# A change to a kernel

A Trainium2 kernel in Tile for eight cores. Each change is traced through the code before it is run; then its result is given, and at the end why.

## The inputs

From the reference program:

~~~python
kernel_name = 'mk_conv_seq_d1_conv_nchw128_3ff15c'
_drawn_inputs = setup_float32
def setup_float32(seed: int = 0):
    np.random.seed(seed)
    _w = jnp.asarray
    def _rec_inputs():
        import jax
        import jax.numpy as jnp
        _gk = jax.random.key(0)
        x = -9.26e-05 + 0.9999 * jax.random.normal(jax.random.fold_in(_gk, 1), (8, 128, 192, 192), jnp.float32)
        return x
    x = _rec_inputs()
    def _L0_conv_setup():
        import jax, jax.numpy as jnp
        import numpy as np
        DN = ('NCHW', 'OIHW', 'NCHW')
        def fake_quant(x, bits):
            qmax = float(2 ** (bits - 1) - 1)
            scale = jnp.maximum(jnp.max(jnp.abs(x)) / qmax, 1e-08)
            q = jnp.clip(jnp.round(x / scale), -qmax - 1.0, qmax) * scale
            return x + jax.lax.stop_gradient(q - x)
        def qconv(x, w, b, groups, pad):
            xq = fake_quant(x, 8)
            wq = fake_quant(w, 4)
            y = jax.lax.conv_general_dilated(xq, wq, window_strides=(1, 1), padding=[(pad, pad), (pad, pad)], feature_group_count=groups, dimension_numbers=DN)
            return y + b[None, :, None, None]
        key = jax.random.key(0)
        ks = jax.random.split(key, 9)
        B, C, H, W = (8, 128, 192, 192)
        x = jax.random.normal(ks[0], (B, C, H, W), dtype=jnp.float32)
        s3 = 1.0 / np.sqrt(9.0)
        s1 = 1.0 / np.sqrt(float(C))
        w1 = jax.random.uniform(ks[1], (C, 1, 3, 3), jnp.float32, -s3, s3)
        b1 = jax.random.uniform(ks[2], (C,), jnp.float32, -s3, s3)
        p1 = jax.random.uniform(ks[3], (C, C, 1, 1), jnp.float32, -s1, s1)
        pb1 = jax.random.uniform(ks[4], (C,), jnp.float32, -s1, s1)
        w2 = jax.random.uniform(ks[5], (C, 1, 3, 3), jnp.float32, -s3, s3)
        b2 = jax.random.uniform(ks[6], (C,), jnp.float32, -s3, s3)
        p2 = jax.random.uniform(ks[7], (C, C, 1, 1), jnp.float32, -s1, s1)
        pb2 = jax.random.uniform(ks[8], (C,), jnp.float32, -s1, s1)
        return {'x': x, 'w1': w1, 'b1': b1, 'p1': p1, 'pb1': pb1, 'w2': w2, 'b2': b2, 'p2': p2, 'pb2': pb2}
    _L0_conv_all = _L0_conv_setup()
    _L0_conv_in = {k: v for k, v in _L0_conv_all.items() if k in ('w1', 'b1', 'p1', 'pb1', 'w2', 'b2', 'p2', 'pb2', )}
    del _L0_conv_all
    return {
        "x": x,
        "L0_conv_w1": _L0_conv_in["w1"],
        "L0_conv_b1": _L0_conv_in["b1"],
        "L0_conv_p1": _L0_conv_in["p1"],
        "L0_conv_pb1": _L0_conv_in["pb1"],
        "L0_conv_w2": _L0_conv_in["w2"],
        "L0_conv_b2": _L0_conv_in["b2"],
        "L0_conv_p2": _L0_conv_in["p2"],
        "L0_conv_pb2": _L0_conv_in["pb2"],
    }
def setup_float32(seed=0):
    import zlib
    import numpy as np
    out = dict(_drawn_inputs(seed))
    spreads = {}
    factors = {'L0_conv_b1': 3.1, 'L0_conv_pb1': 7.097}
    for name, (base, spread) in spreads.items():
        noise = np.random.default_rng([zlib.crc32(name.encode()), seed]).standard_normal(out[name].shape)
        drawn = base * np.exp(spread * noise) if base else spread * noise
        out[name] = jnp.asarray(drawn.astype(out[name].dtype))
    for name, factor in factors.items():
        out[name] = (out[name] * factor).astype(out[name].dtype)
    return out
def setup_inputs():
    return {k: jnp.asarray(v).astype(jnp.bfloat16) for k, v in setup_float32(0).items()}
~~~

## The kernel

This version passes the check below. Lines that stand in the diff are not repeated here, as marked.

~~~python
# ... lines 1 to 5 stand in the diff
AX = mybir.AxisListType
F16, F32, BF16 = DT.float16, DT.float32, DT.bfloat16
GROUP = [list(range(8))]
OFF = 1536.0
MAGIC = 12582912.0
# ... lines 11 to 30 stand in the diff
        for i, nm in enumerate(("L0_conv_w1", "L0_conv_w2")):
            S.dma_start(out=wn[:, i, :], in_=ins[nm][:, :, :, :].rearrange("c o h w -> c (o h w)"))
        for i, nm in enumerate(("L0_conv_p1", "L0_conv_p2")):
# ... lines 34 to 91 stand in the diff
                        for dx in range(3):
                            tap = 3 * (dyy - rho) + dx
# ... lines 94 to 193 stand in the diff
                            for g in range(4):
                                for c in range(2):
                                    o = (16 * c + dyy) * PITCH + 64 * j + dx + 1
                                    rhs = wt[32 * g : 32 * g + 32, o : o + 16 * PITCH].rearrange(
# ... lines 198 to 204 stand in the diff
                                        stop=(n == 11),
# ... lines 206 to 227 stand in the diff
                    rx[:, 0:1],
                    OFF,
                    ALU.mult,
                    ALU.add,
                )
                if j == 0:
                    if s > 0:
# ... lines 235 to 271 stand in the diff
                        stop=(g == 3),
                        tile_position=(32 * t, 0),
                        skip_group_check=True,
                    )
            return ps
# ... lines 277 to 305 stand in the diff
                    for r in range(2):
                        eng.tensor_scalar(
                            o[:, r],
                            Y[s][j][:, 2 * c + r, :].rearrange("p (k w) -> p k w", w=64),
                            q2[:, 0:1],
                            OFF,
                            ALU.mult,
                            ALU.add,
                        )
                if s < NS - 1:
                    eng.tensor_scalar(
# ... lines 317 to 350 stand in the diff
~~~

## The check

Each version is built for the chip and then run in the instruction-level simulator with its race detector on. The run must end, and the outputs must be finite and agree with the reference within bounds. A version can fail by a data race, a semaphore race, a deadlock, NaN or inf, wrong values, a read of memory that it has not written, or a refusal by the build. The simulator fills memory that was never written with NaN and refuses most reads of bytes that still belong to an earlier tile. Tile gives a tile its slot at its first write; tiles of one tag take their slots in the order in which the code first writes them, while other ready work may be reordered; a deadlock over slots is found when the kernel is built.

## Change 1, to the kernel above

~~~diff
--- before.py
+++ after.py
@@ -1,5 +1,9 @@
+from contextlib import ExitStack
+import concourse.bass_isa as bass_isa
+from concourse.kernels.custom_comms.operand import get_peer_info
+from concourse.libnrt import ArmIdentity
+from concourse.masks import make_identity
 from concourse import mybir
-from concourse.masks import make_identity
 DT = mybir.dt
 ALU = mybir.AluOpType
 AF = mybir.ActivationFunctionType
@@ -11,20 +15,55 @@
 PITCH = 194
 NS = 6
 WIN = 36 * PITCH
+ROP = bass_isa.ReduceOp.max
 def input_shard_spec():
     return {"x": (("core_a", "core_b", "hbm"), None, None, None)}
+def unit_schedule():
+    slabs = [(r, s) for s in range(NS) for r in range(1, 8)]
+    free = [("init", w, ("w", w)) for w in range(2)]
+    order, owner = [], {}
+    own = 0
+    while own < NS or slabs:
+        if own < NS:
+            order.append(("own", own))
+            free.append(("comp", own, ("y", own)))
+            free.append(("own", own, ("x", own)))
+            own += 1
+        for _ in range(2):
+            if slabs:
+                u = slabs.pop(0)
+                ev = free.pop(0)
+                owner[u] = (ev[:2], ev[2])
+                order.append(("rem", u))
+                free.append(("rem", u, ev[2]))
+    return order, owner
 def kernel(tc, ins, outs):
     nc = tc.nc
     V, S, G, PE = nc.vector, nc.scalar, nc.gpsimd, nc.tensor
     x, out = ins["x"], outs[0]
-    from contextlib import ExitStack
     with ExitStack() as es:
         xp = es.enter_context(tc.sbuf_pool(name="xp", bufs=1))
         yp = es.enter_context(tc.sbuf_pool(name="yp", bufs=1))
+        wpool = es.enter_context(tc.sbuf_pool(name="wp", bufs=1))
+        tp = es.enter_context(tc.sbuf_pool(name="tp", bufs=2))
         cp = es.enter_context(tc.sbuf_pool(name="cp", bufs=1))
-        pp = es.enter_context(tc.psum_pool(name="pp", bufs=4))
+        pp = es.enter_context(tc.psum_pool(name="pp", bufs=2))
         xb = [xp.tile([128, 6144], BF16, name=f"x{s}") for s in range(NS)]
         Y = [[yp.tile([128, 4, 512], F16, name=f"y{s}_{j}") for j in range(3)] for s in range(NS)]
+        wins = [wpool.tile([128, WIN], F16, name=f"win{i}") for i in range(2)]
+        got = [cp.tile([1, 8, 1], F32, name=f"got{i}") for i in range(4)]
+        ysh = [Y[s][j][:] for s in range(NS) for j in range(3)]
+        order, owner = unit_schedule()
+        units = sorted(owner, key=lambda u: (u[1], u[0]))
+        cc = es.enter_context(
+            tc.collective(
+                replica_groups=GROUP,
+                shared_outs=[g[:] for g in got] + [t[:] for t in xb] + ysh + [t[:] for t in wins],
+                sems=5 + len(units),
+            )
+        )
+        credit = cc.sems[4]
+        arrival = {u: cc.sems[5 + i] for i, u in enumerate(units)}
         wn = cp.tile([128, 2, 9], BF16, name="wn")
         pn = cp.tile([128, 2, 128], BF16, name="pn")
         bn = cp.tile([128, 4], BF16, name="bn")
@@ -34,58 +73,88 @@
             S.dma_start(out=pn[:, i, :], in_=ins[nm][:, :, :, :].rearrange("c i h w -> c (i h w)"))
         for i, nm in enumerate(("L0_conv_b1", "L0_conv_pb1", "L0_conv_b2", "L0_conv_pb2")):
             S.dma_start(out=bn[:, i : i + 1], in_=ins[nm][:].rearrange("(c o) -> c o", o=1))
-        for s in range(NS):
-            n = 2 if s < NS - 1 else 4
-            w = 32 // n
-            for h in range(n):
-                nc.sync.dma_start(
-                    out=xb[s][:, h * w * 192 : (h + 1) * w * 192],
-                    in_=x[0, :, 32 * s + h * w : 32 * s + (h + 1) * w, :].rearrange("c h w -> c (h w)"),
-                )
+        xflat = x[0, :, :, :].rearrange("c h w -> c (h w)")
+        pieces = [(s, j * 2048, 2048) for s in range(NS) for j in range(3)]
+        pieces[-1:] = [(NS - 1, 4096, 1024), (NS - 1, 5120, 1024)]
+        for s, o, w in pieces:
+            nc.sync.dma_start(out=xb[s][:, o : o + w], in_=xflat[:, 6144 * s + o : 6144 * s + o + w])
+        ctr = [0]
+        def sc(w=1):
+            ctr[0] += 1
+            return cp.tile([128, w], F32, name=f"sc{ctr[0]}")
+        acc = cp.tile([128, 2048], F16, name="acc")
+        def fold(a, n, to):
+            while n > to:
+                n //= 2
+                V.tensor_tensor(a[:, 0:n], a[:, 0:n], a[:, n : 2 * n], ALU.max)
+        def allmax(i, src, width):
+            loc, par, one = sc(), sc(), cp.tile([1, 1], F32, name=f"one{i}")
+            fold(src, width, 256)
+            V.tensor_reduce(loc[:], src[:, 0:256], AX.X, ALU.max)
+            G.partition_all_reduce(par[:], loc[:], 128, ROP)
+            cc.remote_dma_broadcast_einops(got[i][:], par[0:1, :], remote_sem=cc.sems[i], repeat="R p f -> S p R f")
+            cc.wait_inc(cc.sems[i], 16, acquire=[got[i][:]])
+            V.tensor_reduce(one[:], got[i][:].rearrange("p r f -> p (r f)"), AX.X, ALU.max)
+            res = sc()
+            G.partition_broadcast(res[:], one[:])
+            return res
+        accb = acc[:, 0:512].bitcast(BF16)
+        for n, (s, o, w) in enumerate(pieces):
+            j, q = o // 2048, o % 2048
+            t = Y[s][j][:].rearrange("p a b -> p (a b)")[:, q : q + w]
+            src = xb[s][:, o : o + w]
+            if j < 2:
+                S.activation(t.bitcast(BF16), src, AF.Abs)
+            else:
+                V.tensor_scalar(t.bitcast(DT.uint16), src.bitcast(DT.uint16), 0x7FFF, None, ALU.bitwise_and)
+            tb = t.bitcast(BF16)
+            if n == 0:
+                fold(tb, w, 1024)
+                V.tensor_tensor(accb, tb[:, 0:512], tb[:, 512:1024], ALU.max)
+            else:
+                fold(tb, w, 512)
+                V.tensor_tensor(accb, accb, tb[:, 0:512], ALU.max)
         ident = cp.tile([128, 128], F16, name="ident")
         make_identity(nc, ident[:])
-        sel = cp.tile([128, 4, 4, 32], F16, name="sel")
+        sel = cp.tile([128, 4, 4, 32], BF16, name="sel")
         for t in range(4):
             G.tensor_copy(sel[:, :, t, :], ident[:].rearrange("p (g c) -> p g c", g=4))
         i32 = cp.tile([128, 32], F16, name="i32")
         G.tensor_tensor(i32[:], ident[:, 0:32], ident[:, 32:64], ALU.add)
         G.tensor_tensor(i32[:], i32[:], ident[:, 64:96], ALU.add)
         G.tensor_tensor(i32[:], i32[:], ident[:, 96:128], ALU.add)
+        D = [cp.tile([128, 12, 64], F16, name=f"D{i}") for i in range(2)]
+        for i in range(2):
+            G.memset(D[i][:], 0.0)
+        grids = [wt[:, 0 : 34 * PITCH].rearrange("p (r c) -> p r c", c=PITCH) for wt in wins]
+        for wt, v in zip(wins, grids):
+            G.memset(v[:, :, 0:2], OFF)
+            G.memset(wt[:, 34 * PITCH : 34 * PITCH + 2], OFF)
+        G.memset(wins[0][:, 0:PITCH], OFF)
         mx = cp.tile([128, 8], F32, name="mx")
         mxa = cp.tile([128, 8], F32, name="mxa")
         for i in range(2):
             V.tensor_reduce(mx[:, 2 * i : 2 * i + 1], wn[:, i, :], AX.X, ALU.max, apply_absolute_value=True)
             V.tensor_reduce(mx[:, 2 * i + 1 : 2 * i + 2], pn[:, i, :], AX.X, ALU.max, apply_absolute_value=True)
         V.tensor_reduce(mx[:, 4:8], bn[:].rearrange("p (a b) -> p a b", b=1), AX.X, ALU.max, apply_absolute_value=True)
-        import concourse.bass_isa as bass_isa
-        ROP = bass_isa.ReduceOp.max
         G.partition_all_reduce(mxa[:], mx[:], 128, ROP)
-        sw = cp.tile([128, 4], F32, name="sw")
+        sw, rsw = sc(4), sc(4)
         V.tensor_scalar(sw[:], mxa[:, 0:4], 1.0 / 7.0, 1e-8, ALU.mult, ALU.max)
-        rsw = cp.tile([128, 4], F32, name="rsw")
         V.reciprocal(rsw[:], sw[:])
         wf = cp.tile([128, 128], F32, name="wf")
         wq = cp.tile([128, 2, 9], F32, name="wq")
         pq = cp.tile([128, 2, 128], F16, name="pq")
         bw = cp.tile([128, 4], BF16, name="bw")
-        p_sum = cp.tile([128, 2], F32, name="psum_p")
-        D = [cp.tile([128, 12, 64], F16, name=f"D{i}") for i in range(2)]
         Ds = [cp.tile([128, 12, 64], F16, name=f"Ds{i}") for i in range(2)]
         Wp = [cp.tile([128, 4, 128], F16, name=f"Wp{i}") for i in range(2)]
         Wps = cp.tile([128, 4, 128], F16, name="Wps")
         bL = cp.tile([128, 4, 4], F32, name="bL")
-        wsum = cp.tile([128, 2], F32, name="wsum")
+        wsum, psm = sc(2), sc(2)
         prep = cp.tile([128, 4, 4, 32], F16, name="prep")
         for i in range(2):
             V.tensor_scalar(wf[:, 0:9], wn[:, i, :], rsw[:, 2 * i : 2 * i + 1], MAGIC, ALU.mult, ALU.add)
             V.tensor_scalar(wq[:, i, :], wf[:, 0:9], MAGIC, None, ALU.subtract)
             V.tensor_reduce(wsum[:, i : i + 1], wq[:, i, :], AX.X, ALU.add)
-            V.tensor_scalar(wf[:], pn[:, i, :], rsw[:, 2 * i + 1 : 2 * i + 2], MAGIC, ALU.mult, ALU.add)
-            V.tensor_scalar(pq[:, i, :], wf[:], MAGIC, None, ALU.subtract)
-            V.tensor_reduce(p_sum[:, i : i + 1], pq[:, i, :], AX.X, ALU.add)
-            V.tensor_copy(bw[:, 2 * i : 2 * i + 1], bn[:, 2 * i : 2 * i + 1])
-            V.tensor_copy(bw[:, 2 * i + 1 : 2 * i + 2], wsum[:, i : i + 1])
-            G.memset(D[i][:], 0.0)
             for dyy in range(4):
                 for rho in range(2):
                     if 0 <= dyy - rho <= 2:
@@ -94,100 +163,75 @@
                             G.tensor_scalar(
                                 D[i][:, 3 * dyy + dx, 32 * rho : 32 * rho + 32], i32[:], wq[:, i, tap : tap + 1], None, ALU.mult
                             )
-            pw_ps = pp.tile([128, 2, 512], F32, name="ps")
+            V.tensor_scalar(wf[:], pn[:, i, :], rsw[:, 2 * i + 1 : 2 * i + 2], MAGIC, ALU.mult, ALU.add)
+            V.tensor_scalar(pq[:, i, :], wf[:], MAGIC, None, ALU.subtract)
+            V.tensor_reduce(psm[:, i : i + 1], pq[:, i, :], AX.X, ALU.add)
+            G.tensor_copy(bw[:, 2 * i : 2 * i + 1], bn[:, 2 * i : 2 * i + 1])
+            G.tensor_copy(bw[:, 2 * i + 1 : 2 * i + 2], wsum[:, i : i + 1])
             for t in range(4):
-                V.tensor_copy(prep[:, :, t, :], pq[:, i, :].rearrange("p (g c) -> p g c", g=4))
+                G.tensor_copy(prep[:, :, t, :], pq[:, i, :].rearrange("p (g c) -> p g c", g=4))
+            ps = pp.tile([128, 4, 512], F32, name="ps")
             for g in range(4):
                 PE.matmul(
-                    pw_ps[:, 0, 128 * g : 128 * g + 128],
+                    ps[:, 0, 128 * g : 128 * g + 128],
                     prep[:, g, :, :].rearrange("p t c -> p (t c)"),
                     ident[:],
                     start=True,
                     stop=True,
                 )
-            V.tensor_copy(Wp[i][:], pw_ps[:, 0, :].rearrange("p (g c) -> p g c", g=4))
-        bwh = cp.tile([128, 4], F16, name="bwh")
-        V.tensor_copy(bwh[:], bw[:])
-        selb = cp.tile([128, 512], BF16, name="selb")
-        V.tensor_copy(selb[:], sel[:].rearrange("p g t c -> p (g t c)"))
-        bl_ps = pp.tile([128, 2, 512], F32, name="ps")
+            S.activation(Wp[i][:].rearrange("p g c -> p (g c)"), ps[:, 0, :], AF.Identity, bias=0.0)
+        ps = pp.tile([128, 4, 512], F32, name="ps")
         for g in range(4):
-            PE.matmul(bl_ps[:, 0, 4 * g : 4 * g + 4], selb[:, 128 * g : 128 * g + 128], bw[:], start=True, stop=True)
-        V.tensor_copy(bL[:], bl_ps[:, 0, 0:16].rearrange("p (g c) -> p g c", g=4))
-        ctr = [0]
-        def sc(w=1):
-            ctr[0] += 1
-            return cp.tile([128, w], F32, name=f"sc{ctr[0]}")
-        def pow2_floor(dst, src, eng):
-            V.tensor_scalar(dst.bitcast(DT.uint32), src.bitcast(DT.uint32), 0x7F800000, None, ALU.bitwise_and)
-        def allmax(i, src, width):
-            loc, par, got, one = sc(), sc(), cp.tile([1, 8, 1], F32, name=f"got{i}"), cp.tile([1, 1], F32, name=f"one{i}")
-            w = width
-            while w > 256:
-                w //= 2
-                V.tensor_tensor(src[:, 0:w], src[:, 0:w], src[:, w : 2 * w], ALU.max)
-            V.tensor_reduce(loc[:], src[:, 0:w], AX.X, ALU.max)
-            G.partition_all_reduce(par[:], loc[:], 128, ROP)
-            with tc.collective(replica_groups=GROUP, shared_outs=[got[:]], sems=1) as cc:
-                cc.remote_dma_broadcast_einops(got[:], par[0:1, :], remote_sem=cc.sems[0], repeat="R p f -> S p R f")
-                cc.wait_inc(cc.sems[0], 16, acquire=[got[:]])
-            V.tensor_reduce(one[:], got[:].rearrange("p r f -> p (r f)"), AX.X, ALU.max)
-            G.partition_broadcast(loc[:], one[:])
-            return loc
-        acc = cp.tile([128, 2048], F16, name="acc")
-        accb = acc[:].bitcast(BF16)
-        first = True
-        for s in range(NS):
-            for j in range(3):
-                t = Y[s][j][:].rearrange("p a b -> p (a b)")
-                src = xb[s][:, 2048 * j : 2048 * j + 2048]
-                if j == 1:
-                    S.activation(t.bitcast(BF16), src, AF.Abs)
-                else:
-                    V.tensor_scalar(t.bitcast(DT.uint16), src.bitcast(DT.uint16), 0x7FFF, None, ALU.bitwise_and)
-                if first:
-                    V.tensor_copy(accb, t.bitcast(BF16))
-                    first = False
-                else:
-                    V.tensor_tensor(accb, accb, t.bitcast(BF16), ALU.max)
-        Mx = allmax(0, accb, 2048)
-        sx, rx, a1, ra1, t1, k1 = sc(), sc(), sc(), sc(), sc(), sc()
+            PE.matmul(
+                ps[:, 0, 4 * g : 4 * g + 4],
+                sel[:, g, :, :].rearrange("p t c -> p (t c)"),
+                bw[:],
+                start=True,
+                stop=True,
+            )
+        S.activation(bL[:].rearrange("p g c -> p (g c)"), ps[:, 0, 0:16], AF.Identity, bias=0.0)
+        Mx = allmax(0, accb, 512)
+        sx, rx = sc(), sc()
         V.tensor_scalar(sx[:], Mx[:], 1.0 / 127.0, 1e-8, ALU.mult, ALU.max)
         V.reciprocal(rx[:], sx[:])
-        def dw_scalars(i, s_in):
-            a, ra, t, k, bb, qq = sc(), sc(), sc(), sc(), sc(4), sc(4)
-            V.tensor_tensor(a[:], s_in[:], sw[:, 2 * i : 2 * i + 1], ALU.mult)
-            V.reciprocal(ra[:], a[:])
-            V.tensor_scalar(t[:], mxa[:, 4 + 2 * i : 5 + 2 * i], ra[:, 0:1], 8001.0, ALU.mult, ALU.add)
+        def dw_scalars(i, s_in, r_in):
+            a, ra, bb, qq, u = sc(), sc(), sc(4), sc(4), sc()
+            k = pow2_scale_b(i, r_in)
+            S.activation(
+                Ds[i][:].rearrange("p a b -> p (a b)"), D[i][:].rearrange("p a b -> p (a b)"), AF.Identity, scale=k[:, 0:1]
+            )
+            G.tensor_tensor(a[:], s_in[:], sw[:, 2 * i : 2 * i + 1], ALU.mult)
+            G.tensor_tensor(ra[:], r_in[:], rsw[:, 2 * i : 2 * i + 1], ALU.mult)
+            G.tensor_scalar(bb[:], bL[:, :, 2 * i], ra[:, 0:1], None, ALU.mult)
+            G.tensor_scalar(qq[:], bL[:, :, 2 * i + 1], OFF, None, ALU.mult)
+            G.tensor_tensor(bb[:], bb[:], qq[:], ALU.subtract)
+            G.tensor_scalar(bb[:], bb[:], k[:, 0:1], None, ALU.mult)
+            V.reciprocal(u[:], k[:])
+            G.tensor_tensor(u[:], u[:], a[:], ALU.mult)
+            return u, bb
+        bsc = [sc(), sc(), sc()]
+        V.tensor_tensor(bsc[0][:], mxa[:, 4:5], rsw[:, 0:1], ALU.mult)
+        V.tensor_tensor(bsc[1][:], mxa[:, 5:6], rsw[:, 1:2], ALU.mult)
+        V.tensor_tensor(bsc[2][:], mxa[:, 6:7], rsw[:, 2:3], ALU.mult)
+        def pow2_of(b, r_in, base, top, cap):
+            t, k = sc(), sc()
+            V.tensor_scalar(t[:], b[:], r_in[:, 0:1], base, ALU.mult, ALU.add)
             V.reciprocal(t[:], t[:])
-            V.tensor_scalar(t[:], t[:], 57000.0, 1.0, ALU.mult, ALU.min)
-            pow2_floor(k[:], t[:], V)
-            V.tensor_scalar(Ds[i][:], D[i][:], k[:, 0:1], None, ALU.mult)
-            V.tensor_scalar(bb[:], bL[:, :, 2 * i], ra[:, 0:1], None, ALU.mult)
-            V.tensor_scalar(qq[:], bL[:, :, 2 * i + 1], OFF, None, ALU.mult)
-            V.tensor_tensor(bb[:], bb[:], qq[:], ALU.subtract)
-            V.tensor_scalar(bb[:], bb[:], k[:, 0:1], None, ALU.mult)
-            return a, k, bb
-        a1, k1, bias1 = dw_scalars(0, sx)
-        wp_cm = tc.sbuf_pool(name="wp", bufs=2)
-        wpool = wp_cm.__enter__()
-        wins = [wpool.tile([128, WIN], F16, name="win") for _ in range(2)]
-        for wt in wins:
-            v = wt[:, 0 : 34 * PITCH].rearrange("p (r c) -> p r c", c=PITCH)
-            G.memset(v[:, :, 0:2], OFF)
-            G.memset(wt[:, 34 * PITCH : 34 * PITCH + 2], OFF)
-        G.memset(wins[0][:, 0:PITCH], OFF)
-        def grid(wt):
-            return wt[:, 0 : 34 * PITCH].rearrange("p (r c) -> p r c", c=PITCH)
+            V.tensor_scalar(t[:], t[:], top, cap, ALU.mult, ALU.min)
+            V.tensor_scalar(k[:].bitcast(DT.uint32), t[:].bitcast(DT.uint32), 0x7F800000, None, ALU.bitwise_and)
+            return k
+        def pow2_scale_b(i, r_in):
+            return pow2_of(bsc[2 * i], r_in, 8001.0, 57000.0, 1.0)
+        u1, bias1 = dw_scalars(0, sx, rx)
         def dw_stage(i, fill, bias):
-            first = True
             for s in range(NS):
-                wt = wins[s % 2]
+                wt, v = wins[s % 2], grids[s % 2]
                 if s == NS - 1:
-                    G.memset(grid(wt)[:, 33, :], OFF)
-                fill(s, wt)
+                    G.memset(v[:, 33, :], OFF)
+                fill(s, wt, v)
                 for j in range(3):
-                    ps = [pp.tile([128, 2, 512], F32, name="ps") for _ in range(2)]
+                    last = s == NS - 1 and j == 2
+                    ps = pp.tile([128, 4, 512], F32, name="ps")
                     for dyy in range(4):
                         for dx in range(3):
                             n = 3 * dyy + dx
@@ -198,7 +242,7 @@
                                         "p (k q) -> p k q", q=2 * PITCH
                                     )[:, :, 0:64]
                                     PE.matmul(
-                                        ps[g // 2][64 * c : 64 * c + 64, g % 2, :],
+                                        ps[64 * c : 64 * c + 64, g, :],
                                         Ds[i][32 * g : 32 * g + 32, n, :],
                                         rhs,
                                         start=(n == 0),
@@ -206,22 +250,27 @@
                                         tile_position=(32 * g, 64 * c),
                                         skip_group_check=True,
                                     )
+                    m = tp.tile([128, 1024], F32, name="scr")[:].bitcast(F16)
+                    y = Y[s][j][:].rearrange("p a b -> p (a b)")
                     for g in range(4):
-                        S.activation(Y[s][j][:, g, :], ps[g // 2][:, g % 2, :], AF.Identity, bias=bias[:, g : g + 1])
-                    m = tp.tile([128, 2048], F16, name="mask")
-                    y = Y[s][j][:].rearrange("p a b -> p (a b)")
-                    V.tensor_scalar(m[:].bitcast(DT.uint16), y.bitcast(DT.uint16), 0x7FFF, None, ALU.bitwise_and)
-                    if first:
-                        V.tensor_copy(acc[:], m[:])
-                        first = False
-                    else:
-                        V.tensor_tensor(acc[:], acc[:], m[:], ALU.max)
-        def fill_x(s, wt):
-            v = grid(wt)
-            r0, r1 = max(0, 32 * s - 1), min(192, 32 * s + 33)
+                        if last and g % 2:
+                            V.tensor_scalar(Y[s][j][:, g, :], ps[:, g, :], bias[:, g : g + 1], None, ALU.add)
+                        else:
+                            S.activation(Y[s][j][:, g, :], ps[:, g, :], AF.Identity, bias=bias[:, g : g + 1])
+                    for g in range(0, 4, 2 if last else 4):
+                        w = 1024 if last else 2048
+                        ms, ys = m[:, 0:w], y[:, 512 * g : 512 * g + w]
+                        V.tensor_scalar(ms.bitcast(DT.uint16), ys.bitcast(DT.uint16), 0x7FFF, None, ALU.bitwise_and)
+                        if s == 0 and j == 0:
+                            fold(ms, w, 1024)
+                            V.tensor_tensor(acc[:, 0:512], ms[:, 0:512], ms[:, 512:1024], ALU.max)
+                        else:
+                            fold(ms, w, 512)
+                            V.tensor_tensor(acc[:, 0:512], acc[:, 0:512], ms[:, 0:512], ALU.max)
+        def fill_x(s, wt, v):
+            eng = V if s == 0 else G
             for j in range(3):
-                c0, c1 = (0, 65) if j == 0 else ((65, 129) if j == 1 else (129, 192))
-                eng = V if s == 0 else G
+                c0, c1 = ((0, 65), (65, 129), (129, 192))[j]
                 eng.tensor_scalar(
                     v[:, 1:33, 2 + c0 : 2 + c1],
                     xb[s][:].rearrange("p (r c) -> p r c", c=192)[:, :, c0:c1],
@@ -235,37 +284,33 @@
                         eng.tensor_scalar(v[:, 0, 2:194], xb[s - 1][:, 31 * 192 :], rx[:, 0:1], OFF, ALU.mult, ALU.add)
                     if s < NS - 1:
                         eng.tensor_scalar(v[:, 33, 2:194], xb[s + 1][:, 0:192], rx[:, 0:1], OFF, ALU.mult, ALU.add)
-        tp_cm = tc.sbuf_pool(name="tp", bufs=2)
-        tp = tp_cm.__enter__()
         dw_stage(0, fill_x, bias1)
-        def next_scale(i, a, k):
-            M, sn, q, u = allmax(i, acc[:], 2048), sc(), sc(), sc()
-            V.reciprocal(u[:], k[:])
-            V.tensor_tensor(u[:], u[:], a[:], ALU.mult)
-            V.tensor_tensor(sn[:], M[:], u[:], ALU.mult)
-            V.tensor_scalar(sn[:], sn[:], 1.0 / 127.0, 1e-8, ALU.mult, ALU.max)
-            V.reciprocal(q[:], sn[:])
-            V.tensor_tensor(q[:], q[:], u[:], ALU.mult)
-            return sn, q
-        s1, q1 = next_scale(1, a1, k1)
-        a2, ra2, t2, k2, bias2, u2 = sc(), sc(), sc(), sc(), sc(), sc()
-        V.tensor_tensor(a2[:], s1[:], sw[:, 1:2], ALU.mult)
-        V.reciprocal(ra2[:], a2[:])
-        V.tensor_scalar(t2[:], mxa[:, 5:6], ra2[:, 0:1], 113792.0, ALU.mult, ALU.add)
-        V.reciprocal(t2[:], t2[:])
-        V.tensor_scalar(t2[:], t2[:], 60000.0, 0.5, ALU.mult, ALU.min)
-        pow2_floor(k2[:], t2[:], V)
-        V.tensor_scalar(Wps[:], Wp[0][:], k2[:, 0:1], None, ALU.mult)
-        V.tensor_scalar(bias2[:], bn[:, 1:2], ra2[:, 0:1], None, ALU.mult)
-        V.tensor_scalar(u2[:], p_sum[:, 0:1], OFF, None, ALU.mult)
-        V.tensor_tensor(bias2[:], bias2[:], u2[:], ALU.subtract)
-        V.tensor_scalar(bias2[:], bias2[:], k2[:, 0:1], None, ALU.mult)
+        def next_scale(i, u, width):
+            un, sn, rn, q = sc(), sc(), sc(), sc()
+            V.tensor_scalar(un[:], u[:], 1.0 / 127.0, None, ALU.mult)
+            M = allmax(i, acc, width)
+            V.tensor_scalar(sn[:], M[:], un[:, 0:1], 1e-8, ALU.mult, ALU.max)
+            V.reciprocal(rn[:], sn[:])
+            V.tensor_tensor(q[:], rn[:], u[:], ALU.mult)
+            return sn, rn, q
+        s1, r1, q1 = next_scale(1, u1, 512)
+        k2 = pow2_of(bsc[1], r1, 113792.0, 60000.0, 0.5)
+        S.activation(Wps[:].rearrange("p g c -> p (g c)"), Wp[0][:].rearrange("p g c -> p (g c)"), AF.Identity, scale=k2[:, 0:1])
+        a2, ra2, bias2, t2, u2 = sc(), sc(), sc(), sc(), sc()
+        G.tensor_tensor(ra2[:], r1[:], rsw[:, 1:2], ALU.mult)
+        G.tensor_scalar(bias2[:], bn[:, 1:2], ra2[:, 0:1], None, ALU.mult)
+        G.tensor_scalar(t2[:], psm[:, 0:1], OFF, None, ALU.mult)
+        G.tensor_tensor(bias2[:], bias2[:], t2[:], ALU.subtract)
+        G.tensor_scalar(bias2[:], bias2[:], k2[:, 0:1], None, ALU.mult)
+        G.tensor_tensor(a2[:], s1[:], sw[:, 1:2], ALU.mult)
+        V.reciprocal(u2[:], k2[:])
+        G.tensor_tensor(u2[:], u2[:], a2[:], ALU.mult)
         def pw_mm(s, j, W):
-            ps = [pp.tile([128, 2, 512], F32, name="ps") for _ in range(2)]
+            ps = pp.tile([128, 4, 512], F32, name="ps")
             for g in range(4):
                 for t in range(4):
                     PE.matmul(
-                        ps[t // 2][:, t % 2, :],
+                        ps[:, t, :],
                         W[32 * t : 32 * t + 32, g, :],
                         Y[s][j][32 * t : 32 * t + 32, g, :],
                         start=(g == 0),
@@ -277,29 +322,28 @@
         n = 0
         for s in range(NS):
             for j in range(3):
+                last = n == 17
                 eng = V if n % 9 == 0 else G
                 eng.tensor_scalar(Y[s][j][:], Y[s][j][:], q1[:, 0:1], OFF, ALU.mult, ALU.add)
                 ps = pw_mm(s, j, Wps)
-                for h in range(2):
-                    if n % 2 == 1 and h == 1:
-                        V.tensor_scalar(Y[s][j][:, 2 * h : 2 * h + 2, :], ps[h][:], bias2[:, 0:1], 0.0, ALU.add, ALU.max)
-                    else:
-                        S.activation(Y[s][j][:, 2 * h : 2 * h + 2, :], ps[h][:], AF.Relu, bias=bias2[:, 0:1])
+                na = 2 if last else (4 if n % 3 == 2 else 3)
+                S.activation(Y[s][j][:, 0:na, :], ps[:, 0:na, :], AF.Relu, bias=bias2[:, 0:1])
+                if na < 4:
+                    V.tensor_scalar(Y[s][j][:, na:4, :], ps[:, na:4, :], bias2[:, 0:1], 0.0, ALU.add, ALU.max)
                 y = Y[s][j][:].rearrange("p a b -> p (a b)")
                 if n == 0:
                     V.tensor_copy(acc[:], y)
                 else:
                     V.tensor_tensor(acc[:], acc[:], y, ALU.max)
                 n += 1
-        s2, q2 = next_scale(2, a2, k2)
-        a3, k3, bias3 = dw_scalars(1, s2)
-        def fill_z(s, wt):
-            v = grid(wt)
+        s2, r2, q2 = next_scale(2, u2, 2048)
+        u3, bias3 = dw_scalars(1, s2, r2)
+        def fill_z(s, wt, v):
             eng = V if s == 0 else G
             if s == 0:
                 G.memset(wt[:, 0:PITCH], OFF)
             else:
-                eng.tensor_copy(v[:, 0, 2:194], grid(wins[(s - 1) % 2])[:, 32, 2:194])
+                eng.tensor_copy(v[:, 0, 2:194], grids[(s - 1) % 2][:, 32, 2:194])
             for j in range(3):
                 for c in range(2):
                     o = v[:, 1 + 16 * c : 17 + 16 * c, 2 + 64 * j : 66 + 64 * j].rearrange("p (k r) w -> p r k w", r=2)
@@ -317,34 +361,78 @@
                         v[:, 33, 2 + 64 * j : 66 + 64 * j], Y[s + 1][j][:, 0, 0:64], q2[:, 0:1], OFF, ALU.mult, ALU.add
                     )
         dw_stage(1, fill_z, bias3)
-        s3, q3 = next_scale(3, a3, k3)
+        s3, r3, q3 = next_scale(3, u3, 512)
         a4, bias4 = sc(), sc()
         V.tensor_tensor(a4[:], s3[:], sw[:, 3:4], ALU.mult)
-        V.tensor_scalar(bias4[:], p_sum[:, 1:2], a4[:, 0:1], OFF, ALU.mult, ALU.mult)
-        V.tensor_tensor(bias4[:], bn[:, 3:4], bias4[:], ALU.subtract)
-        tp_cm.__exit__(None, None, None)
-        wp_cm.__exit__(None, None, None)
-        rp = es.enter_context(tc.sbuf_pool(name="rp", bufs=1))
+        V.tensor_scalar(bias4[:], psm[:, 1:2], a4[:, 0:1], -OFF, ALU.mult, ALU.mult)
+        V.tensor_tensor(bias4[:], bias4[:], bn[:, 3:4], ALU.add)
         for s in range(NS):
             for j in range(3):
                 V.tensor_scalar(Y[s][j][:], Y[s][j][:], q3[:, 0:1], OFF, ALU.mult, ALU.add)
                 ps = pw_mm(s, j, Wp[1])
                 xv = xb[s][:].rearrange("p (c k r w) -> p c r k w", c=2, r=2, w=192)
                 for h in range(2):
-                    tmp = rp.tile([128, 2, 512], F32, name="tmp", bufs=2)
-                    S.activation(tmp[:], ps[h][:], AF.Relu, bias=bias4[:, 0:1], scale=a4[:, 0:1])
+                    tmp = tp.tile([128, 1024], F32, name="scr")[:].rearrange("p (a b) -> p a b", a=2)
+                    S.activation(tmp, ps[:, 2 * h : 2 * h + 2, :], AF.Relu, bias=bias4[:, 0:1], scale=a4[:, 0:1])
                     for r in range(2):
                         xa = xv[:, h, r, :, 64 * j : 64 * j + 64]
-                        G.tensor_tensor(xa, tmp[:, r, :].rearrange("p (k w) -> p k w", w=64), xa, ALU.add)
-        rx_t = rp.tile([128, 8, 1536], BF16, name="rx")
-        for ch in range(24):
-            s, o = ch // 4, ch % 4
-            with tc.collective(replica_groups=GROUP, shared_outs=[rx_t[:]], sems=1) as cc:
-                inc = cc.remote_dma_broadcast_einops(
-                    rx_t[:], xb[s][:, 1536 * o : 1536 * o + 1536], remote_sem=cc.sems[0], repeat="R p f -> S p R f"
-                )
-                cc.wait_inc(cc.sems[0], inc, acquire=[rx_t[:]])
-            for r in range(8):
-                nc.sync.dma_start(
-                    out=out[r, :, 8 * ch : 8 * ch + 8, :].rearrange("c h w -> c (h w)"), in_=rx_t[:, r, :]
-                )
+                        eng = G if s == 0 and h == 1 else V
+                        eng.tensor_tensor(xa, tmp[:, r, :].rearrange("p (k w) -> p k w", w=64), xa, ALU.add)
+        def slot_parts(slot):
+            kind, i = slot
+            if kind == "y":
+                return [Y[i][j][:].rearrange("p a b -> p (a b)").bitcast(BF16) for j in range(3)]
+            if kind == "x":
+                return [xb[i][:]]
+            return [wins[i][:, 0:6144].bitcast(BF16)]
+        by_logical = {a.logical: a for a in (ArmIdentity(k, n=128) for k in range(128))}
+        oflat = out[:, :, :, :].rearrange("b c h w -> b c (h w)")
+        for arm in tc.SwitchCoreId([mybir.EngineType.Pool, mybir.EngineType.SP], n=128):
+            rank = arm.logical % 8
+            base = arm.logical - rank
+            if rank == 0:
+                todo = list(units)
+                def grant(events):
+                    while todo and owner[todo[0]][0] in events:
+                        u = todo.pop(0)
+                        info = get_peer_info(arm.pa, by_logical[base + u[0]].pa)
+                        cc.remote_sem_update(
+                            credit,
+                            pid=info.peer_pid,
+                            routing_id=info.peer_routing_id,
+                            dma_engine_mask=info.peer_dma_mask & -info.peer_dma_mask,
+                            release=slot_parts(owner[u][1]),
+                        )
+                done = {("init", 0), ("init", 1)} | {("comp", s) for s in range(NS)}
+                grant(done)
+                for kind, u in order:
+                    r, s = (0, u) if kind == "own" else u
+                    if kind == "own":
+                        src = [xb[s][:]]
+                    else:
+                        src = slot_parts(owner[u][1])
+                        info = get_peer_info(by_logical[base + r].pa, arm.pa)
+                        cc.wait_inc(
+                            arrival[u], len(src) * info.peer_dma_mask.bit_count(), acquire=src
+                        )
+                    w = 6144 // len(src)
+                    for i, ap in enumerate(src):
+                        nc.sync.dma_start(out=oflat[r, :, 6144 * s + w * i : 6144 * s + w * i + w], in_=ap)
+                    done.add((kind, u))
+                    grant(done)
+                assert not todo
+            else:
+                info = get_peer_info(arm.pa, by_logical[base].pa)
+                for s in range(NS):
+                    cc.wait_inc(credit, 1, block_collective=True)
+                    dst = slot_parts(owner[rank, s][1])
+                    w = 6144 // len(dst)
+                    for i, ap in enumerate(dst):
+                        cc.remote_dma(
+                            ap,
+                            xb[s][:, w * i : w * i + w],
+                            remote_sem=arrival[rank, s],
+                            pid=info.peer_pid,
+                            routing_id=info.peer_routing_id,
+                            dma_engine_mask=info.peer_dma_mask,
+                        )
~~~

### Trace

1. The hunks, in order.
- Imports: adds `ExitStack`, `bass_isa`, `get_peer_info` and `ArmIdentity`.
- `unit_schedule` assigns 42 remote slabs to slots w, y and x.
- Pools: `pp` falls to 2 buffers. `wins` and four `got` tiles are allocated up front, and one collective with `5 + len(units)` semaphores spans the kernel.
- Loads become `pieces`. The abs-max uses `fold` into `acc[:, 0:512]`.
- `sel` becomes BF16, and the `D` and border memsets move early. Weight preparation moves partly to `G` and `S`.
- Scalars become `pow2_of`, `bsc` and `next_scale` with reciprocals passed along.
- `dw_stage` and `pw_mm` use one `[128, 4, 512]` PSUM tile. The tag `scr` serves as both mask and `tmp`.
- The output gather becomes a credit/arrival protocol in which rank 0 alone writes `out`.

2. Space. PSUM: `[128, 4, 512]` F32 is 8192 bytes, which is 4 banks; two buffers take exactly 8 banks. SBUF bytes per partition: x 6×12288 = 73728; Y 18×4096 = 73728; wins 2×13968 = 27936; scr 2×4096 = 8192; acc 4096. This gives 187680. The small tiles (D and Ds 6144, Wp/Wps 3072, sel and prep 2048, pn/pq/wf 1536, the rest with about sixty `sc` tiles a few KiB) bring it to about 203000. The Trainium skill gives about 208 KiB usable, 212992 bytes, so more than 5 KiB remains.

3. Loads and the first maximum. `pieces[-1:]` replaces (5, 4096, 2048) with two 1024-wide pieces, so x5 is still covered to 6144. At n=0, `fold(tb, 2048, 1024)` leaves 1024 and the next line writes all 512 columns of `accb`. A middle piece folds 2048→1024→512. The last, o=5120, has j=2, q=1024 and folds once. Does folding damage data? It acts on Y scratch, which `dw_stage` rewrites later; `xb` is only read. `allmax(0, accb, 512)` folds to 256 and reduces exactly `src[:, 0:256]`. Every byte read is written first.

4. Names and preparation. `dw_scalars` calls `pow2_scale_b`, which is defined below it; is it bound at the call? The call `u1, bias1 = dw_scalars(0, sx, rx)` stands after `pow2_scale_b`, `pow2_of` and `bsc`, so it is. Indices: mxa columns 4, 5, 6 are b1, pb1, b2, paired with rsw 0, 1, 2 (w1, p1, w2), which match. `sel` and `bw` are both BF16 in the matmul. The PSUM results are drained by `S.activation`, not by `G`, which the Trainium skill says cannot touch PSUM. The new G operands (`bn`, `wsum`, `pq`, `bL`) are all SBUF.

5. Algebra. The old `t` used mxa/(s·sw); the new one uses mxa·rsw·r, the same up to rounding, and `k` remains one power of two on each use. `u = a/k`. `next_scale` gives sn = max(M·u/127, 1e-8) and q = u/sn, as before. `bias4` = psm·a4·(−1536) + bn equals the old subtraction. `Ds` and `Wps` come from `AF.Identity` with a power-of-two scale, which keeps integer weights exact in F16.

6. `dw_stage`. For each (s, j), 12 taps × 4 g × 2 c write `ps[64 * c : 64 * c + 64, g, :]`. Bank g receives only row tile 32g, so two row tiles never meet in one bank. The two c halves occupy different quadrants, so a `start` on one does not clear the other's bits. At the end (s=5, j=2), V drains g=1, 3 while S drains g=0, 2: different banks. The mask at (0,0) folds 2048 to 1024 and initialises `acc[:, 0:512]`; a middle trip folds to 512; the last makes two 1024-wide passes over y columns 0–1023 and 1024–2047, which reuse the same `ms` in order on V. `next_scale(1, u1, 512)` reads no more than was written.

7. Window bounds. The last read is c=1, dyy=3, j=2, dx=2: row 19, plus 14 from k, is row 33, column 131; its 64 elements end at 33·194+194 = 34·194. The two-element memset at `34 * PITCH` covers that. The column memset covers 0:2 on all 34 rows, and row 0 of wins[0] is set before the s=0 fill. Row 33 at s=5 is set on wins[1]. No NaN fill is reached.

8. `pw_mm` and its drains. Bank t holds row tile 32t, accumulated over g from 0 to 3. For n=0, `na` is 3: S reads banks 0–2 and V bank 3. For n=2, S reads all four. For n=17, they take two each. `acc` is written in full at n=0, then width 2048 is folded. In the last stage, `tmp` is an S write of 1024 floats from two banks into `scr`, and each `xa` add is in place on V or G after it. These hold.

9. `got`. The old per-reduction collectives go, and their entry synchronisation with them. Could a peer's second broadcast overwrite a `got` still being read? Each reduction has its own `got[i]` and `cc.sems[i]`, used once, with a wait of 16 on a fresh semaphore, the same count as before. Nothing local writes `got`, so an early arrival does no harm.

10. Schedule. Free starts as w0, w1. own 0 appends y0, x0; (1,0) takes w0, (2,0) takes w1, own 1 follows, (3,0) takes y0, (4,0) takes x0, (5,0) takes w0 after rem (1,0). The first `grant` releases (1,0), (2,0), (3,0) and stops at (4,0), which needs own 0. That is the next item in `order`, so (4,0) is granted; after rem (1,0), (5,0) is granted. Can the chain stall? Every event is appended before the unit that pops it, and `todo` has the same (s, r) order as the `rem` entries, so every wait follows its own credit. No cycle appears.

11. Counts. Each credit uses `mask & -mask`, one engine, so +1; rank r waits for 1 per s, in ascending s as granted. A single credit semaphore per core has one sender. An arrival sums `len(src) * info.peer_dma_mask.bit_count()`, matching three DMAs for a y slot and one for x or w, each on the same sender-to-rank-0 mask. Each unit has its own arrival semaphore, so no other increment can meet that wait.

12. Slot reuse. Does a slab land on bytes still in use? A w grant comes after the last dw stage, with `release=slot_parts(...)`; x0 is granted only after `done.add(("own", 0))`, and its release names `xb[0]`, which the out DMA reads. The output DMA reads follow `acquire=src`. Sizes: 3×2048, 6144 and 6144 of 6984, all valid. `out` regions, 6 slabs for each of 8 images, are each written once.

13. Remaining doubt: the other ranks write no `out`, and the internals of `remote_sem_update`, of `release` and of closing the long collective are not visible; the printed lines show no fault there. The riskiest new access is the remote write into a reused slot such as `xb[0]`, closed by `release=slot_parts(owner[u][1])` before the credit and `cc.wait_inc(credit, 1, block_collective=True)` before the send. A pass is expected.

Verdict before the run: it passes the check (chance of passing: 73 in 100).

### Result

The version failed with a semaphore race.

~~~text
concourse.bass_interp.WorkerRaceCondition: Worker process crashed during simulation: 2 (exit code 1), 3 (exit code 1), 4 (exit code 1), 5 (exit code 1), 6 (exit code 1), 7 (exit code 1), 8 (exit code 1)
Worker 2 raised bass_rust.SemaphoreRace: core 0 (I-5398) increments semaphore 105:collective_4_88 from 2 to 3 and is ordered neither after Pool (I-5533)'s wait for it >= 2 nor after core 0 (I-5380) (incremented it to 2), which that wait counted: on hardware it may land first and be what that wait saw instead.
(The other workers' errors are in this exception's `raised`, and on stderr.)
~~~

## Trying a fix

The message, on worker 2, concerns `credit = cc.sems[4]`. Core 0's I-5380 raises it to 2 and I-5398 to 3; Pool's I-5533 waits for at least 2, most likely on rank 1. Recounting `unit_schedule`, credit (1,1) follows (5,0), which needs slab (1,0) received in w0, so credit 2 is ordered after wait 1. Credit (1,2) takes y3, free since `("comp", 3)`; x1, filled by (1,1), is granted only later, to (4,2). Nothing therefore orders credit 3 after wait 2, and two writes of one ring are unordered, so credit 3 may stand in for credit 2 and release a send early. The change's single `credit` for six grants set this off. Each slab needs its own credit semaphore; extra acknowledgements would alter the schedule. Arrivals already have one each.

~~~diff
--- before.py
+++ after.py
@@ -60,9 +60,9 @@
                 replica_groups=GROUP,
                 shared_outs=[g[:] for g in got] + [t[:] for t in xb] + ysh + [t[:] for t in wins],
-                sems=5 + len(units),
+                sems=4 + NS + len(units),
             )
         )
-        credit = cc.sems[4]
-        arrival = {u: cc.sems[5 + i] for i, u in enumerate(units)}
+        credit = [cc.sems[4 + s] for s in range(NS)]
+        arrival = {u: cc.sems[4 + NS + i] for i, u in enumerate(units)}
         wn = cp.tile([128, 2, 9], BF16, name="wn")
         pn = cp.tile([128, 2, 128], BF16, name="pn")
@@ -398,5 +398,5 @@
                         info = get_peer_info(arm.pa, by_logical[base + u[0]].pa)
                         cc.remote_sem_update(
-                            credit,
+                            credit[u[1]],
                             pid=info.peer_pid,
                             routing_id=info.peer_routing_id,
@@ -425,5 +425,5 @@
                 info = get_peer_info(arm.pa, by_logical[base].pa)
                 for s in range(NS):
-                    cc.wait_inc(credit, 1, block_collective=True)
+                    cc.wait_inc(credit[s], 1, block_collective=True)
                     dst = slot_parts(owner[rank, s][1])
                     w = 6144 // len(dst)
~~~

Every credit semaphore on a sending core now receives one increment and meets one wait for 1, so no other credit can satisfy it. The collective asks for 4 + 6 + 42 = 52 semaphores instead of 47; with number 105 at index 4, the last would be about 152, below 256 if they are consecutive. Send order and slots are unchanged. The remaining risk is a hidden fault in the slab transfers or in the padding of rank 0's arm at the join. Chance of passing: 84 in 100.

The patched version passed the check.

The pass confirms that one credit semaphore per slab removes the reported race, and that 52 semaphores fit; the patched version was not run on a chip. The patch cures the fault: no credit can satisfy another slab's wait, and it adds no order between grants. It gives up only five more semaphores. The worker's rank was inferred from the schedule. The words "release a send early" above go no further than this: the send may start before credit 2 lands. In the order of the code core 0 gives credit 2, with its `release=`, before credit 3, and no printed line shows that a send let through by credit 3 would find its slot still in use. No other printed place needs the same mend, since arrivals are already separate.

## Why change 1 failed

A wait for at least a count can trust it only if an increment from another core that it did not count is ordered after the wait or after the increments that it did count. Two writes are not ordered merely because one sender or one ring carries them. Before the change each output transfer had a collective of its own, with `sems=1` and one wait, and there was no `credit` semaphore.

On a chip only the checker objects, as far as the printed lines show: no run shows credits of one sender landing out of order or a slab overwriting live bytes, and the Trainium skill's shared-semaphore warning concerns data DMAs in flight, not these updates.

The trace in hindsight. Step 11 went wrong. It closed the credit with "A single credit semaphore per core has one sender" and asked whether a foreign increment could meet the wait only for arrivals: "no other increment can meet that wait". It assumed that one sender means ordered increments, though six increments and six rising totals share `cc.sems[4]`.

Step 10's schedule, carried further, shows the gap. A grant follows from `owner[todo[0]][0] in events`, an event of some slot, not from the peer's previous wait. The third credit of rank 1 is granted right after (7, 1), on rem (6, 0), which stands before rem (1, 1) in `order`. It can therefore be issued while the peer still waits for the second, which the printed code shows before any run.

Step 13 named the credit wait as part of what closes the riskiest write, without asking which increment that wait counts. The patched version needs no answer to that question, since each credit semaphore has a single increment.

To carry over. Where a core waits for rising counts on one semaphore that is raised several times, by one other core or by several, check that each later increment is ordered after the wait for the earlier count or after the earlier increment landing; a single sender does not give that order.
